# Expert FFN loop: PSUM banks redistributed between up and down projections, and the down stage moved one step later

A Trainium2 kernel in raw Bass, reviewed for correctness before it was run.

## The reference

~~~python
import numpy as np
import jax
import jax.numpy as jnp
def _softmax(x, axis=-1):
    return jax.nn.softmax(x, axis=axis)
def _gelu(x):
    return jax.nn.gelu(x, approximate=True)
def _silu(x):
    return jax.nn.silu(x)
def _sigmoid(x):
    return jax.nn.sigmoid(x)
def _layernorm(x, axis=-1, eps=1e-05):
    m = jnp.mean(x, axis=axis, keepdims=True)
    v = jnp.var(x, axis=axis, keepdims=True)
    return (x - m) / jnp.sqrt(v + eps)
def _scatter_add(tgt, idx, src, axis=0):
    return tgt.at[idx].add(src)
def _segment_sum(src, seg, n):
    return jax.ops.segment_sum(src, seg, n)
kernel_name = 'mk_xattn_ffn_d1_seqx_r8_581a45'
def setup_inputs(seed: int=0):
    np.random.seed(seed)
    _w = jnp.asarray
    def _rec_inputs():
        import jax
        import jax.numpy as jnp
        _rk = jax.random.key(seed)
        x = -0.000125 + 0.9999 * jax.random.normal(jax.random.fold_in(_rk, 1), (16, 128, 256), jnp.float32)
        _lenS = 128 - jax.random.randint(jax.random.fold_in(_rk, 7), (16,), 0, max(1, 128 // 4) + 1, jnp.int32)
        _lenS2 = 128 - jax.random.randint(jax.random.fold_in(_rk, 8), (16,), 0, max(1, 128 // 4) + 1, jnp.int32)
        _ctx_2048P = jax.random.normal(jax.random.fold_in(_rk, 11), (16, 16, 256), jnp.float32)
        _ctx_2048c = jax.random.dirichlet(jax.random.fold_in(_rk, 511), 0.3 * jnp.ones((16,), jnp.float32), (16, 128))
        _ctx_2048t = jnp.einsum('bsk,bkd->bsd', _ctx_2048c, _ctx_2048P)
        _ctx_2048t = _ctx_2048t * jax.lax.rsqrt(jnp.mean(jnp.square(_ctx_2048t)) + 1e-12) * 0.953939
        ctx_2048 = -1.52775e-05 + 0.999936 * (_ctx_2048t + 0.3 * jax.random.normal(jax.random.fold_in(_rk, 611), (16, 128, 256), jnp.float32))
        return (x, ctx_2048)
    x, ctx_2048 = _rec_inputs()
    def _L0_xattn_setup():
        import jax, jax.numpy as jnp
        import numpy as np
        B, DIM1, DIM2, LATENT, T = (16, 128, 128, 64, 256)
        LN_EPS = 1e-05
        key = jax.random.key(seed)
        ks = jax.random.split(key, 8)
        def xavier(k, shape):
            fan_out, fan_in = shape
            std = float(np.sqrt(2.0 / (fan_in + fan_out)))
            return jax.random.normal(k, shape, dtype=jnp.float32) * std
        return {'input1': jax.random.normal(ks[0], (B, DIM1, T), dtype=jnp.float32), 'input2': jax.random.normal(ks[1], (B, DIM2, T), dtype=jnp.float32), 'theta_w': xavier(ks[2], (LATENT, DIM2)), 'theta_b': jnp.zeros((LATENT,), jnp.float32), 'phi_w': xavier(ks[3], (LATENT, DIM1)), 'phi_b': jnp.zeros((LATENT,), jnp.float32), 'g_w': xavier(ks[4], (LATENT, DIM1)), 'g_b': jnp.zeros((LATENT,), jnp.float32), 'ln_gamma': jnp.ones((LATENT, T), jnp.float32), 'ln_beta': jnp.zeros((LATENT, T), jnp.float32), 'out_w': xavier(ks[5], (DIM2, LATENT)), 'out_b': jnp.zeros((DIM2,), jnp.float32)}
    _L0_xattn_all = _L0_xattn_setup()
    _L0_xattn_in = {k: v for k, v in _L0_xattn_all.items() if k in ('theta_w', 'theta_b', 'phi_w', 'phi_b', 'g_w', 'g_b', 'ln_gamma', 'ln_beta', 'out_w', 'out_b')}
    del _L0_xattn_all
    def _L0_ffn_setup():
        import jax, jax.numpy as jnp
        import numpy as np
        DIM = 256
        INTER = 176
        E = 16
        TOPK = 4
        G = 4
        TOPK_G = 2
        N_SHARED = 2
        SHARED_INTER = N_SHARED * INTER
        ROUTE_SCALE = 1.0
        def _moe_forward(x, Wg, W1, W3, W2, Ws1, Ws3, Ws2):
            B, S, D = x.shape
            xt = x.reshape(-1, D)
            T = xt.shape[0]
            scores = jax.nn.softmax(xt @ Wg.T, axis=-1)
            sg = scores.reshape(T, G, E // G)
            group_scores = sg.max(axis=-1)
            gidx = jax.lax.top_k(group_scores, TOPK_G)[1]
            gmask = jax.nn.one_hot(gidx, G, dtype=jnp.float32).sum(axis=1) > 0
            masked = jnp.where(gmask[:, :, None], sg, -jnp.inf).reshape(T, E)
            topi = jax.lax.top_k(masked, TOPK)[1]
            weights = jnp.take_along_axis(scores, topi, axis=1) * ROUTE_SCALE
            combine = jnp.zeros((T, E), xt.dtype).at[jnp.arange(T)[:, None], topi].add(weights)
            h = jax.nn.silu(jnp.einsum('td,eid->eti', xt, W1)) * jnp.einsum('td,eid->eti', xt, W3)
            expert_out = jnp.einsum('eti,edi->etd', h, W2)
            y = jnp.einsum('etd,te->td', expert_out, combine)
            z = jax.nn.silu(xt @ Ws1.T) * (xt @ Ws3.T) @ Ws2.T
            return (y + z).reshape(B, S, D)
        key = jax.random.key(seed)
        ks = jax.random.split(key, 8)
        s = 0.02
        x = jax.random.normal(ks[0], (1, 256, DIM), dtype=jnp.float32)
        Wg = jax.random.normal(ks[1], (E, DIM), dtype=jnp.float32) * s
        W1 = jax.random.normal(ks[2], (E, INTER, DIM), dtype=jnp.float32) * s
        W3 = jax.random.normal(ks[3], (E, INTER, DIM), dtype=jnp.float32) * s
        W2 = jax.random.normal(ks[4], (E, DIM, INTER), dtype=jnp.float32) * s
        Ws1 = jax.random.normal(ks[5], (SHARED_INTER, DIM), dtype=jnp.float32) * s
        Ws3 = jax.random.normal(ks[6], (SHARED_INTER, DIM), dtype=jnp.float32) * s
        Ws2 = jax.random.normal(ks[7], (DIM, SHARED_INTER), dtype=jnp.float32) * s
        return {'x': x, 'Wg': Wg, 'W1': W1, 'W3': W3, 'W2': W2, 'Ws1': Ws1, 'Ws3': Ws3, 'Ws2': Ws2}
    _L0_ffn_all = _L0_ffn_setup()
    _L0_ffn_in = {k: v for k, v in _L0_ffn_all.items() if k in ('Wg', 'W1', 'W3', 'W2', 'Ws1', 'Ws3', 'Ws2')}
    del _L0_ffn_all
    return {'x': x, 'ctx_2048': ctx_2048, 'L0_xattn_theta_w': _L0_xattn_in['theta_w'], 'L0_xattn_theta_b': _L0_xattn_in['theta_b'], 'L0_xattn_phi_w': _L0_xattn_in['phi_w'], 'L0_xattn_phi_b': _L0_xattn_in['phi_b'], 'L0_xattn_g_w': _L0_xattn_in['g_w'], 'L0_xattn_g_b': _L0_xattn_in['g_b'], 'L0_xattn_ln_gamma': _L0_xattn_in['ln_gamma'], 'L0_xattn_ln_beta': _L0_xattn_in['ln_beta'], 'L0_xattn_out_w': _L0_xattn_in['out_w'], 'L0_xattn_out_b': _L0_xattn_in['out_b'], 'L0_ffn_Wg': _L0_ffn_in['Wg'], 'L0_ffn_W1': _L0_ffn_in['W1'], 'L0_ffn_W3': _L0_ffn_in['W3'], 'L0_ffn_W2': _L0_ffn_in['W2'], 'L0_ffn_Ws1': _L0_ffn_in['Ws1'], 'L0_ffn_Ws3': _L0_ffn_in['Ws3'], 'L0_ffn_Ws2': _L0_ffn_in['Ws2']}
def reference(x, ctx_2048, L0_xattn_theta_w, L0_xattn_theta_b, L0_xattn_phi_w, L0_xattn_phi_b, L0_xattn_g_w, L0_xattn_g_b, L0_xattn_ln_gamma, L0_xattn_ln_beta, L0_xattn_out_w, L0_xattn_out_b, L0_ffn_Wg, L0_ffn_W1, L0_ffn_W3, L0_ffn_W2, L0_ffn_Ws1, L0_ffn_Ws3, L0_ffn_Ws2):
    import jax
    import jax.numpy as jnp
    def _L0_xattn_ref(input1, input2, theta_w, theta_b, phi_w, phi_b, g_w, g_b, ln_gamma, ln_beta, out_w, out_b):
        import jax, jax.numpy as jnp
        import numpy as np
        B, DIM1, DIM2, LATENT, T = (16, 128, 128, 64, 256)
        LN_EPS = 1e-05
        theta_x = jnp.einsum('ld,bdt->btl', theta_w, input2) + theta_b
        phi_x = jnp.einsum('ld,bdt->blt', phi_w, input1) + phi_b[:, None]
        scores = jnp.einsum('btl,bls->bts', theta_x, phi_x)
        p = jax.nn.softmax(scores, axis=-1)
        g_x = jnp.einsum('ld,bdt->btl', g_w, input1) + g_b
        t_x = jnp.einsum('bts,bsl->blt', p, g_x)
        mu = jnp.mean(t_x, axis=(1, 2), keepdims=True)
        var = jnp.var(t_x, axis=(1, 2), keepdims=True)
        h = (t_x - mu) * jax.lax.rsqrt(var + LN_EPS) * ln_gamma + ln_beta
        h = jax.nn.relu(h)
        w_t = jnp.einsum('ol,blt->bot', out_w, h) + out_b[None, :, None]
        return w_t + input2
    def _L0_ffn_ref(x, Wg, W1, W3, W2, Ws1, Ws3, Ws2):
        import jax, jax.numpy as jnp
        import numpy as np
        DIM = 256
        INTER = 176
        E = 16
        TOPK = 4
        G = 4
        TOPK_G = 2
        N_SHARED = 2
        SHARED_INTER = N_SHARED * INTER
        ROUTE_SCALE = 1.0
        def _moe_forward(x, Wg, W1, W3, W2, Ws1, Ws3, Ws2):
            B, S, D = x.shape
            xt = x.reshape(-1, D)
            T = xt.shape[0]
            scores = jax.nn.softmax(xt @ Wg.T, axis=-1)
            sg = scores.reshape(T, G, E // G)
            group_scores = sg.max(axis=-1)
            gidx = jax.lax.top_k(group_scores, TOPK_G)[1]
            gmask = jax.nn.one_hot(gidx, G, dtype=jnp.float32).sum(axis=1) > 0
            masked = jnp.where(gmask[:, :, None], sg, -jnp.inf).reshape(T, E)
            topi = jax.lax.top_k(masked, TOPK)[1]
            weights = jnp.take_along_axis(scores, topi, axis=1) * ROUTE_SCALE
            combine = jnp.zeros((T, E), xt.dtype).at[jnp.arange(T)[:, None], topi].add(weights)
            h = jax.nn.silu(jnp.einsum('td,eid->eti', xt, W1)) * jnp.einsum('td,eid->eti', xt, W3)
            expert_out = jnp.einsum('eti,edi->etd', h, W2)
            y = jnp.einsum('etd,te->td', expert_out, combine)
            z = jax.nn.silu(xt @ Ws1.T) * (xt @ Ws3.T) @ Ws2.T
            return (y + z).reshape(B, S, D)
        return _moe_forward(x, Wg, W1, W3, W2, Ws1, Ws3, Ws2)
    x = x + _L0_xattn_ref(_layernorm(x, axis=-1), ctx_2048, L0_xattn_theta_w, L0_xattn_theta_b, L0_xattn_phi_w, L0_xattn_phi_b, L0_xattn_g_w, L0_xattn_g_b, L0_xattn_ln_gamma, L0_xattn_ln_beta, L0_xattn_out_w, L0_xattn_out_b)
    x = x + _L0_ffn_ref(_layernorm(x, axis=-1), L0_ffn_Wg, L0_ffn_W1, L0_ffn_W3, L0_ffn_W2, L0_ffn_Ws1, L0_ffn_Ws3, L0_ffn_Ws2)
    return x
_drawn_inputs = setup_inputs
def setup_inputs(seed=0):
    import zlib
    import numpy as np
    out = dict(_drawn_inputs(seed))
    spreads = {'L0_xattn_theta_b': (0.0, 0.1),
     'L0_xattn_phi_b': (0.0, 2.0),
     'L0_xattn_g_b': (0.0, 0.1),
     'L0_xattn_ln_gamma': (1.0, 0.2),
     'L0_xattn_ln_beta': (0.0, 0.1),
     'L0_xattn_out_b': (0.0, 0.534)}
    factors = {'L0_ffn_Wg': 8.0,
     'L0_ffn_W1': 8.0,
     'L0_ffn_W3': 8.0,
     'L0_ffn_W2': 8.0,
     'L0_ffn_Ws1': 4.418,
     'L0_ffn_Ws3': 4.368,
     'L0_ffn_Ws2': 4.372}
    for name, (base, spread) in spreads.items():
        noise = np.random.default_rng([zlib.crc32(name.encode()), seed]).standard_normal(out[name].shape)
        drawn = base * np.exp(spread * noise) if base else spread * noise
        out[name] = jnp.asarray(drawn.astype(out[name].dtype))
    for name, factor in factors.items():
        out[name] = (out[name] * factor).astype(out[name].dtype)
    return out
~~~

## The kernel before

This version passed the check below.

Parts that the change does not touch are left out, as marked.

~~~python
from contextlib import ExitStack
import numpy as np
import concourse.bass as bass
from concourse import mybir
ALU = mybir.AluOpType
ACT = mybir.ActivationFunctionType
AX = mybir.AxisListType
F32 = mybir.dt.float32
F16 = mybir.dt.float16
I32 = mybir.dt.int32
U32 = mybir.dt.uint32
P = 128
B = 16
T = 256
L = 64
NE = 16
NU = NE + 2
NF = 176
FA, FB = P, NF - P
FZ = P - 2 * FB
NG = 4
TOPG = 2
TOPK = 4
EPS = 1e-5
WS = 64.0
REGION = B * P + P
NT = (B * P * TOPK + NE * (P - 1)) // P + 1
NT += -NT % 8
SLOTS = NE * REGION
# ... lines 30 to 32 left out
WU = W13 + W2
WH = WU // 2
ROW32 = T + 2 * NE
ROW = 2 * ROW32
TOKENS = B * P
COLS = {}
# ... lines 39 to 44 left out
NCOLS = _at
SMALL = COLS["outw"][1] - COLS["thw"][0]
def build(nc, x, ctx_in, params, halves, w_in, out):
    scatter_rows = nc.dram_tensor("slot_rows", (SLOTS + P + 1, ROW32), F32, kind="Internal").ap()
    ranked = nc.dram_tensor("ranked", ((TOPK + 1) * TOKENS + P, T), F32, kind="Internal").ap()
    with ExitStack() as stack:
        def sb(name, shape, dt=F32):
            return stack.enter_context(nc.sbuf_tensor(name, shape, dt))
        def sem(name):
            return stack.enter_context(nc.semaphore(name))
        def span(at, n):
            return slice(at, at + n) if isinstance(at, int) else bass.ds(at, n)
        def wait(eng, s, n):
# ... lines 58 to 74 left out
        rows_all = rows32[:, :].bitcast(F16)
        def tails(of, n):
            return of.rearrange("p (b c) -> p b c", c=ROW32)[:, :, T:ROW32].rearrange("p b (e two) -> p b e two", two=2)[:, :, :, n]
        xT_all = sb("xT_all", [P, B * 4 * P], F16)
# ... lines 79 to 106 left out
        Q = 4
# ... lines 108 to 153 left out
        hid = sb("hid", [P, 2, NF])
        hh = sb("hh", [P, 2, 2 * NF], F16)
        hT = sb("hT", [P, 2, 3 * P], F16)
        RING = 4
        YR = 4
        MR = 8
        _at = [0]
        def reuse(n):
            _at[0] += n
            assert _at[0] <= B * T
            return ctx_all[:, _at[0] - n:_at[0]]
        meta = reuse(MR * 2)
        xT = reuse(MR * 2 * P).bitcast(F16).rearrange("p (j k t) -> p j k t", j=MR, k=4)
        y_sb = reuse(YR * T).rearrange("p (j c) -> p j c", j=YR)
        CB = 4
        def part(n, k):
            at = 2 * WU + (n * TOPK + k) * 2 * CB * T
            return w[:, at:at + 2 * CB * T].bitcast(F32)
        def pair(m):
            return meta[:, 2 * m:2 * m + 1], meta[:, 2 * m + 1:2 * m + 2].bitcast(U32)
        bank = [stack.enter_context(nc.psum_tensor(f"bank{i}", [P, 512], F32)) for i in range(8)]
        TP, GP, SP_, PT, TS, HO, XB, LB = [b[:, :] for b in bank]
        XB16 = XB.bitcast(F16)[:, 0:4 * P]
        ctx_in_s = [sem("ctx_in0"), sem("ctx_in1")]
        par_in, wst_in0, wst_in1 = sem("par_in"), sem("wst_in0"), sem("wst_in1")
        x_in = [sem(f"x_in{i}") for i in range(4)]
        wst_in = [wst_in0, wst_in1]
        names = ("stat_done aggr_done r1_eps r1_done small_hi small_lo base_set xn_ready xhi_ready xlo_ready "
                 "hrlo_ready xc_ready th_mm ph_mm thph_ready g_mm g_ready s_mm max_ready "
                 "p_ready pt_mm pt_ready rs_ready t_mm tx_ready ts_done ta_done tmv_ready st_mm gmv_done lvar_ready "
                 "v_done rs_done hc_done hpre_ready ht_mm hr_ready o_mm xr_ready st2_done mv2_ready "
                 "xn2_ready hi_ready lo_ready xt_mm xt_ready l_mm lg_ready wh_ready wl_ready "
                 "route_max route_z route_e route_sum route_recip route_score group_max group_cmp group_eq group_before "
                 "group_rank group_chosen mask_mult masked top_values top_four top_replaced chosen_diff chosen rank_scan "
                 "rank one_hot weights_set slots slots_by_rank slots_sum dest_set sel_ready pre_mm pre_read "
                 "slot_ready scattered zero_set counts_ready "
                 "table_v tab_set tab_mm table_ready tails_in out_written acc_v meta_set").split()
        S = {n: sem(n) for n in names}
        part_in = [sem(f"part_in{n}") for n in range(B // CB)]
        acc_done = sem("acc_done")
        FFN = "xt_mm xt_ready up_mm silu_ready h_ready hhi_ready hlo_ready ht_mm hT_ready dn_mm y_ready".split()
        SH = {n: sem(f"sh_{n}") for n in FFN}
        EX = {n: sem(f"ex_{n}") for n in FFN}
        LAG = {"hlo_ready": 3, "hT_ready": 4}
        RS = {n: [sem(f"ex_{n}{m}") for m in range(RING)] for n in LAG}
        def ring_count(name, t, rel=None):
            if isinstance(t, int):
                return 16 * (t // RING + 1) + (16 if t % RING >= RING - LAG[name] else 0)
            m = rel % RING
            return 4 * (t - m) + 16 + (16 if m >= RING - LAG[name] else 0)
        y_out = [sem(f"y_out{m}") for m in range(YR)]
        xt_in = [sem(f"xt_in{m}") for m in range(MR)]
        meta_in = [sem(f"meta_in{m}") for m in range(RING)]
        FIRST = 8
        STEPS = B + 5
        B1 = 11
        S_UNROLL = 5
        POOL_LAG = 11
        PACED = 10
        AFTER_COUNT = 5
        R1_WAITS = {0: 1, 4: 2, 7: 4}
        def pipeline(eng, step, shared_step, between=None):
            between = between or (lambda stage, n: None)
            for s in range(FIRST):
                step(s, s % 4)
                between("A", s)
            with eng.Fori(FIRST, B - 3, 4) as i:
                for v in range(4):
# ... lines 222 to 226 left out
        def shared_units(eng, shared_step, first, last, unroll, between):
# ... lines 228 to 235 left out
            for u in range(2):
                shared_step(last, u, first, last)
                between("S", 2 * last + u)
        def tile(s, v, lag, part, count=B):
            if not isinstance(s, int) or 0 <= s - lag < count:
                part(s - lag, (v - lag) % 4)
        def group(s, v, lag, part):
            if (v - lag) % 4 == 0 and (not isinstance(s, int) or 0 <= s - lag < B - 4):
                part(s - lag)
        LONG = 3 * MR
        assert (NT - 2 * RING) % LONG == 0 and NT % MR == 0 and 2 * RING == MR
        def expert_pipeline(eng, step, lags=3, body=MR):
            for s in range(2 * RING):
                step(s, s, None)
            with eng.Fori(2 * RING, NT - body + 1, body) as i:
                for v in range(body):
                    if v % RING == 0:
                        r = eng.snap(4 * (i + v) + 16)
                    step(i + v, v, r)
            for s in range(NT, NT + lags):
                step(s, s % MR + MR, None)
        def load_four(eng, ap, top):
            _, values = nc.values_load_multi_w_load_instructions(
                ap, engines=(eng.engine,), min_val=0, max_val=top,
                skip_runtime_bounds_check_because="made on the chip from counts of tokens, within the bounds for any input")
            return values
        class TileValues:
            def __init__(self, eng, table, top):
                self.eng, self.table, self.top, self.of = eng, table, top, {}
            def load(self, t, at):
                self.of.update(zip(range(at, at + 4), load_four(self.eng, self.table[0:1, span(t, 4)], self.top)))
        def has(s, lag):
            return not isinstance(s, int) or 0 <= s - lag < NT
        def shared(n, lag, first, last):
            return not isinstance(n, int) or 2 * first <= n - lag < 2 * last
        U, H, Y = [TP, GP], [SP_, PT], [TS, HO, XB, LB]
        X16 = [b.bitcast(F16)[:, 0:4 * P] for b in (XB, LB)]
        H16 = [h.bitcast(F16)[:, 0:3 * P] for h in H]
        block = stack.enter_context(nc.Block())
        @block.sync
        def _(sp):
            xv = x.rearrange("b p t -> p b t")
            cv = ctx_in.rearrange("b p t -> p b t")
            x3 = x_all[:, :].rearrange("p (b t) -> p b t", t=T)
            c3 = ctx_all[:, :].rearrange("p (b t) -> p b t", t=T)
            sp.dma_start(x3[:, 0:4, :], xv[:, 0:4, :]).then_inc(x_in[0], 16)
            sp.dma_start(par[:, :], params).then_inc(par_in, 16)
            sp.dma_start(c3[:, 0:4, :], cv[:, 0:4, :]).then_inc(ctx_in_s[0], 16)
            sp.dma_start(hal[:, :], halves).then_inc(par_in, 16)
            for n in range(1, 4):
                sp.dma_start(x3[:, 4 * n:4 * n + 4, :], xv[:, 4 * n:4 * n + 4, :]).then_inc(x_in[n], 16)
# ... lines 287 to 306 left out
            def load_tile(t, m, r):
                if not isinstance(t, int) or t >= MR:
                    sp.wait_ge(EX["up_mm"], t - MR + 1)
                sp.dma_start_transpose(xT[:, m, :, :], scatter_rows[bass.ds(r, P), 0:T].bitcast(F16)).then_inc(xt_in[m], 16)
            for t in range(MR):
                if t % 4 == 0:
                    first = load_four(sp, row_i[:, t:t + 4], SLOTS)
# ... lines 314 to 319 left out
            for m in range(YR):
                sp.wait_ge(y_out[m], 16 * NT // YR)
            rv = ranked[TOKENS:(TOPK + 1) * TOKENS, :].rearrange("(k b p) t -> k p b t", k=TOPK, p=P)
            ov = out.rearrange("b p t -> p b t")
# ... lines 324 to 332 left out
        def _(act):
            A = nc.scalar.activation
            act.wait_ge(par_in, 32)
            def weights_high(s, u):
                j = u % 2
                act.wait_ge(wst_in[j], 8 * s + 16 - 8 * j)
                A(w[:, span(s * WU, WH)], wst[:, j, :], ACT.Copy, scale=WS).then_inc(S["wh_ready"], 1)
            def theta_phi(b, u):
                j = u % 2
# ... lines 342 to 344 left out
                A(th[:, j, :], TP[0:L, 0:T], ACT.Identity, bias=c("thb", L))
                A(ph[:, j, :], TP[0:L, T:2 * T], ACT.Identity, bias=c("phb", L), scale=1 / WS).then_inc(S["thph_ready"], 1)
            def exps(b, u):
                j = u % 2
# ... lines 349 to 355 left out
            def copy_pT(b, u):
                j = u % 2
                act.wait_ge(S["pt_mm"], b + 1)
                wait(act, S["t_mm"], b - 1)
                A(pT[:, j, :], PT, ACT.Copy).then_inc(S["pt_ready"], 1)
            def relu(b, u):
                j = u % 2
                act.wait_ge(S["ht_mm"], b + 1)
                wait(act, S["o_mm"], b - 1)
                A(hr16[0:L, j, 0, :], HO[0:L, 0:T], ACT.Relu).then_inc(S["hr_ready"], 1)
            def high(b, u):
                j = u % 2
                act.wait_ge(S["xn2_ready"], b + 1)
                A(rows_all[:, span(b * ROW, T)], xn2[:, j, :], ACT.Copy).then_inc(S["hi_ready"], 1)
            def normalise(b, u):
                xs = x_all[:, span(b * T, T)]
                by, off = r1[:, span(b, 1)], nb1[:, span(b, 1)]
                if isinstance(b, int) and b in R1_WAITS:
                    act.wait_ge(S["r1_done"], R1_WAITS[b])
                wait(act, S["g_mm"], b - 1)
                wait(act, S["ph_mm"], b - 1)
                own_wait(act)
                A(xn16[:, u % 2, 0, :], xs, ACT.Identity, scale=by, bias=off).then_inc(S["xhi_ready"], 1)
                wait(act, S["xlo_ready"], b - 1)
                own_wait(act)
                A(xn[:, u % 2, :], xs, ACT.Identity, scale=by, bias=off).then_inc(S["xn_ready"], 1)
            def copy_xT(b, u):
                act.wait_ge(S["xt_mm"], b + 1)
                A(xT_all[:, span(b * 4 * P, 4 * P)], XB16, ACT.Copy).then_inc(S["xt_ready"], 1)
            def route_exp(b0):
                act.wait_ge(S["route_z"], b0 + 4)
                A(qe[:, :], qz[:, :], ACT.Exp).then_inc(S["route_e"], 4)
            def step(s, v):
                tile(s, v, 2, exps)
                tile(s, v, 5, copy_xT)
                tile(s, v, 1, theta_phi)
                tile(s, v, 2, copy_pT)
                tile(s, v, 3, relu)
                tile(s, v, 4, high)
                tile(s, v, 0, normalise)
                tile(s, v, 2, weights_high, count=NU)
                group(s, v, 8, route_exp)
            def gate(G, n, j):
                act.wait_ge(G["up_mm"], n + 1)
                A(silu[:, j, :], U[j][:, 0:NF], ACT.Silu, scale=1 / WS).then_inc(G["silu_ready"], 1)
            def hidden_high(G, n, j):
                act.wait_ge(G["h_ready"], n + 1)
                wait(act, G["ht_mm"], n - 1)
                A(hh[:, j, 0:NF], hid[:, j, :], ACT.Copy).then_inc(G["hhi_ready"], 1)
            def sstep(b, u, first, last):
                n = 2 * b + u
                if shared(n, 0, first, last):
                    gate(SH, n, u)
                if shared(n, 1, first, last):
                    act.wait_ge(SH["ht_mm"], n)
                    wait(act, SH["dn_mm"], n - 2)
                    A(hT[:, 1 - u, :], H16[1 - u], ACT.Copy).then_inc(SH["hT_ready"], 1)
                if shared(n, 0, first, last):
                    hidden_high(SH, n, u)
            def between(stage, n):
                if stage == "R":
                    route_exp(B - Q)
            pipeline(act, step, sstep, between)
            flat = scatter_rows.rearrange("r c -> (r c)")
            pairs = TileValues(act, pair_i, SLOTS * ROW32 + T + 2 * NE)
            def load_pair(step_v):
                m = step_v % MR
                at = flat[bass.ds(pairs.of[step_v], P * ROW32)].rearrange("(p c) -> p c", c=ROW32)
                act.dma_start(meta[:, 2 * m:2 * m + 2], at[:, 0:2]).then_inc(meta_in[m % RING], 16)
            def estep(s, step_v, r):
                v = step_v % RING
                k = (v + 1) % 2
                if has(s, 1):
                    gate(EX, s - 1, k)
                if has(s, 4):
                    t = s - 4
                    m = (step_v - 4) % YR
                    wait(act, y_out[m], 4 * (t - m))
                    act.wait_ge(meta_in[m], 4 * (t - m) + 16)
                    act.wait_ge(EX["dn_mm"], t + 1)
                    A(y_sb[:, m, :], Y[m][:, 0:T], ACT.Copy, scale=pair((step_v - 4) % MR)[0]).then_inc(EX["y_ready"], 1)
                if has(s, 0) and step_v % 4 == 0:
                    pairs.load(s, step_v)
                if has(s, 1):
                    hidden_high(EX, s - 1, k)
                if has(s, 0):
                    load_pair(step_v)
            act.wait_ge(S["tails_in"], 16 * (NE + 1))
            act.wait_ge(S["scattered"], 16 * B * TOPK)
            act.wait_ge(S["table_ready"], 1)
            expert_pipeline(act, estep, 4)
            shared_units(act, sstep, B1, B, 1, lambda stage, n: None)
        @block.tensor
        def _(pe):
            mm, tr = nc.tensor.matmul, nc.tensor.transpose
            ident = c("ident")
            pe.wait_ge(par_in, 32)
            pe.wait_ge(S["small_lo"], 1)
            def wparts(to, name, of, rows=P):
                for n, (wpart, part) in enumerate(((0, 0), (0, 1), (1, 0))):
                    i = mm(to, small(name, wpart, rows), of[:, part, :], start=n == 0, stop=n == 2)
                return i
            def theta(b, u):
                if isinstance(b, int) and b in (0, 4):
                    pe.wait_ge(ctx_in_s[b // 4], 16)
                wait(pe, S["thph_ready"], b)
                mm(TP[0:L, 0:T], c("thw"), ctx_all[:, span(b * T, T)], start=True, stop=True).then_inc(S["th_mm"], 1)
            def phi(b, u):
                pe.wait_ge(S["xlo_ready"], b + 1)
                wparts(TP[0:L, T:2 * T], "phw", xn16[:, u % 2, :, :]).then_inc(S["ph_mm"], 1)
            def project_g(b, u):
                pe.wait_ge(S["xlo_ready"], b + 1)
                wait(pe, S["g_ready"], b)
                for h in range(2):
                    for n, (wpart, part) in enumerate(((0, 0), (0, 1), (1, 0))):
                        i = mm(GP[:, h * L:(h + 1) * L], xn16[:, u % 2, part, h * P:(h + 1) * P], small("gw", wpart),
                               start=n == 0, stop=n == 2)
                i.then_inc(S["g_mm"], 1)
            def scores(b, u):
# ... lines 475 to 477 left out
                for h in range(2):
                    i = mm(SP_[:, h * T:(h + 1) * T], th[:, j, h * P:(h + 1) * P], ph[:, j, :], start=True, stop=True)
                i.then_inc(S["s_mm"], 1)
            def transpose_p(b, u):
# ... lines 482 to 484 left out
                for h in range(2):
                    for k in range(2):
                        i = tr(PT[:, k * T + h * P:k * T + h * P + P], p_sb[:, j, h * T + k * P:h * T + k * P + P], ident)
                i.then_inc(S["pt_mm"], 1)
            def attend(b, u):
# ... lines 490 to 498 left out
            def mean_all(b, u):
                j = u % 2
                pe.wait_ge(S["tmv_ready"], b + 1)
                mm(TS[:, 2 * L:2 * L + 2], c("mean"), tmv[:, j, :], start=True, stop=True).then_inc(S["st_mm"], 1)
            def transpose_h(b, u):
                j = u % 2
# ... lines 505 to 510 left out
            def project_out(b, u):
                j = u % 2
                pe.wait_ge(S["hrlo_ready"], b + 1)
                wparts(HO[:, T:2 * T], "outw", hr16[:, j, :, :], L + 1).then_inc(S["o_mm"], 1)
            def transpose_rows(b, u):
                pe.wait_ge(S["lo_ready"], b + 1)
# ... lines 517 to 530 left out
            def count(b0):
                pe.wait_ge(S["sel_ready"], b0 + 4)
                pe.wait_ge(S["lg_ready"], min(b0 + AFTER_COUNT, B) if isinstance(b0, int) else b0 + AFTER_COUNT)
                for u in range(4):
                    for v in range(u + 1):
# ... lines 536 to 540 left out
            def step(s, v):
# ... lines 542 to 552 left out
                tile(s, v, 2, attend)
            def up(done, j, xt, wcol):
                for k in range(2):
                    for wpart, part in ((0, 0), (0, 1), (1, 0)):
# ... lines 557 to 559 left out
            def transpose_hidden(done, j):
                tr(H16[j][:, 0:P], hh[:, j, 0:FA], ident16)
                tr(H16[j][:, P:2 * P], hh[:, j, FA - FZ:NF + FB], ident16)
                tr(H16[j][:, 2 * P:3 * P], hh[:, j, NF + FB:2 * NF], ident16).then_inc(done, 1)
            def down(done, j, y, wcol, start, stop):
                at = wcol + 2 * UP1
                parts = ((0, FA, at), (2, FA, at), (1, P, at + T), (0, FA, at + WH), (1, FZ + FB, at + WH + T))
# ... lines 567 to 570 left out
            def sstep(b, u, first, last):
                n = 2 * b + u
                if isinstance(b, int) and b < 2:
                    if n == 0:
                        pe.wait_ge(S["wl_ready"], 2)
                    for name in (("thph_ready",), ("g_ready", "p_ready"), ("pt_ready", "gmv_done"), ())[n]:
                        pe.wait_ge(S[name], B)
                if shared(n, 0, first, last):
                    wait(pe, SH["h_ready"], n - 1)
                    up(SH["up_mm"], u, lambda k: xT_all[:, span((b * 4 + k) * P, P)], u * WU)
                if shared(n, 1, first, last):
                    pe.wait_ge(SH["hlo_ready"], n)
                    wait(pe, SH["hT_ready"], n - 2)
                    transpose_hidden(SH["ht_mm"], 1 - u)
                if shared(n, 2, first, last):
                    if u == 0:
                        wait(pe, SH["y_ready"], b - 1)
                    pe.wait_ge(SH["hT_ready"], n - 1)
                    down(SH["dn_mm"], u, Y[0], u * WU, start=u == 0, stop=u == 1)
            def transpose_table():
                pe.wait_ge(S["tab_set"], 1)
                for n in range(3):
                    i = tr(LB[0:1, 256 + n * NT:256 + (n + 1) * NT], tab[0:NT, n:n + 1], ident[0:NT, 0:NT])
                i.then_inc(S["tab_mm"], 1)
            def between(stage, n):
                if stage == "S" and n == 4:
                    count(B - Q)
                if stage == "S" and n == 7:
                    transpose_table()
            pipeline(pe, step, sstep, between)
            pe.wait_ge(S["table_ready"], 1)
            pe.wait_ge(S["wl_ready"], NU)
            pe.wait_ge(SH["y_ready"], B1)
            for name in ("xr_ready", "xt_ready", "pre_read"):
                pe.wait_ge(S[name], B)
            weights = TileValues(pe, exp_i, (NU - 1) * WU)
            def estep(s, step_v, r):
                v = step_v % RING
                def ready(name, lag):
                    t = s - lag
                    pe.wait_ge(RS[name][(v - lag) % RING], ring_count(name, t) if r is None else r)
                if r is not None and step_v == 0 or r is None and s == NT:
                    weights.load(s - 4, step_v - 4)
                if has(s, 0) and step_v % 4 == 0:
                    weights.load(s, step_v)
                if has(s, 4):
                    ready("hT_ready", 4)
                    down(EX["dn_mm"], v % 2, Y[v], weights.of[step_v - 4], start=True, stop=True)
                if has(s, 3):
                    ready("hlo_ready", 3)
                    transpose_hidden(EX["ht_mm"], 1 - v % 2)
                if has(s, 0):
                    m = step_v % MR
                    pe.wait_ge(xt_in[m], 2 * (s - m) + 16)
                    wait(pe, EX["h_ready"], s - 1)
                    up(EX["up_mm"], v % 2, lambda q: xT[:, m, q, :], weights.of[step_v])
            expert_pipeline(pe, estep, 4, LONG)
            pe.wait_ge(EX["y_ready"], NT)
            shared_units(pe, sstep, B1, B, 1, lambda stage, n: None)
        @block.vector
        def _(dve):
            V = nc.vector
            rows3 = lambda a, n: a[:, :].rearrange("p (q e) -> p q e", e=n)
            def stats1(n):
                dve.wait_ge(x_in[n], 16)
                for b in range(4 * n, 4 * n + 4):
                    V.bn_stats(st1[:, b, :], x_all[:, b * T:(b + 1) * T]).then_inc(S["stat_done"], 1)
                for b in range(4 * n, 4 * n + 4):
                    dve.wait_ge(S["stat_done"], b + 1)
                    V.bn_aggr(mv1[:, b, :], st1[:, b, :]).then_inc(S["aggr_done"], 1)
            V.memset(pad_rows[:, :], 0.0).then_inc(S["meta_set"], 1)
            V.memset(hr16[L:L + 1, :, 0, :], 1.0)
            V.memset(hr16[L:L + 1, :, 1, :], 0.0)
            stats1(0)
            dve.wait_ge(par_in, 32)
            for name, lag in LAG.items():
                for m in range(RING - lag, RING):
                    dve.sem_inc(RS[name][m], 16)
            dve.wait_ge(S["meta_set"], 1)
            V.tensor_copy(tails(pad_rows[:, :].bitcast(I32), 1), c("pad").unsqueeze(2).broadcast_to([P, 1, NE])).then_inc(S["zero_set"], 1)
            small32 = par[:, small_at:small_at + SMALL]
            V.tensor_scalar(small16[:, 0, :], small32, WS, None, ALU.mult).then_inc(S["small_hi"], 1)
            V.tensor_copy(base[:, :], c("base")).then_inc(S["base_set"], 1)
            dve.wait_ge(S["small_hi"], 1)
            V.scalar_tensor_tensor(small16[:, 1, :], small32, WS, small16[:, 0, :], ALU.mult, ALU.subtract).then_inc(S["small_lo"], 1)
            def relu_low(b, u):
                dve.wait_ge(S["hr_ready"], b + 1)
                V.scalar_tensor_tensor(hr16[0:L, u % 2, 1, :], HO[0:L, 0:T], 0.0, hr16[0:L, u % 2, 0, :], ALU.max, ALU.subtract).then_inc(S["hrlo_ready"], 1)
            def values(b, u):
                j = u % 2
                dve.wait_ge(S["g_mm"], b + 1)
                wait(dve, S["t_mm"], b - 1)
                V.scalar_tensor_tensor(g_sb[:, j, :], GP[:, 0:2 * L], 1 / WS, c("gb"), ALU.mult, ALU.add).then_inc(S["g_ready"], 1)
            def row_max(b, u):
                j = u % 2
                dve.wait_ge(S["s_mm"], b + 1)
                wait(dve, S["p_ready"], b - 1)
                V.tensor_reduce(nmax[:, j, :], SP_.rearrange("p (h t) -> p h t", h=2), AX.X, ALU.max, negate=True).then_inc(S["max_ready"], 1)
            def recip(b, u):
                j = u % 2
                dve.wait_ge(S["p_ready"], b + 1)
                V.reciprocal(rsum[:, j, :], psums[:, j, :]).then_inc(S["rs_ready"], 1)
            def attended(b, u):
                j = u % 2
                dve.wait_ge(S["rs_ready"], b + 1)
                dve.wait_ge(S["t_mm"], b + 1)
                V.tensor_tensor(tx[:, j, :].rearrange("p (h l) -> p h l", h=2), TS[:, 0:2 * L].rearrange("p (h l) -> p h l", h=2),
                                rsum[:, j, :].unsqueeze(2).broadcast_to([P, 2, L]), ALU.mult).then_inc(S["tx_ready"], 1)
            def latent_stats(b, u):
# ... lines 680 to 690 left out
            def latent_all(b, u):
                dve.wait_ge(S["st_mm"], b + 1)
                V.tensor_copy(gmv[:, u % 2, :], TS[:, 2 * L:2 * L + 2]).then_inc(S["gmv_done"], 1)
            def latent_var(b, u):
                j = (u + 1) % 2
                dve.wait_ge(S["gmv_done"], b + 1)
                wait(dve, S["rs_done"], b - 1)
                V.scalar_tensor_tensor(mvar[:, j, 2:3], gmv[:, u % 2, 0:1], gmv[:, u % 2, 0:1], gmv[:, u % 2, 1:2],
                                       ALU.mult, ALU.subtract, reverse1=True).then_inc(S["lvar_ready"], 1)
            def latent_centre(b, u):
                j = u % 2
# ... lines 702 to 708 left out
            def residual(b, u):
                dve.wait_ge(S["o_mm"], b + 1)
                dve.wait_ge(S["xc_ready"], b + 1)
                xs = x_all[:, span(b * T, T)]
                V.scalar_tensor_tensor(xs, HO[:, T:2 * T], 1 / WS, xs, ALU.mult, ALU.add).then_inc(S["xr_ready"], 1)
            def stats2(b, u):
                dve.wait_ge(S["xr_ready"], b + 1)
# ... lines 716 to 728 left out
            def logits(b, u):
                dve.wait_ge(S["l_mm"], b + 1)
                V.tensor_scalar(lg[:, u * NE:(u + 1) * NE], LB[:, u * NE:(u + 1) * NE], 1 / WS, None, ALU.mult).then_inc(S["lg_ready"], 1)
            def weights_low(s, u):
                j = u % 2
# ... lines 734 to 825 left out
            def slots(b0):
# ... lines 827 to 829 left out
                dve.wait_ge(S["slots"], b0 + 4)
                V.tensor_tensor(base[:, :], base[:, :], LB[:, 128:128 + NE], ALU.add).then_inc(S["pre_read"], 4)
            def slots_by_rank(b0):
                dve.wait_ge(S["slots"], b0 + 4)
# ... lines 834 to 874 left out
                group(s, v, 9, mask_mult)
                group(s, v, 10, token_weights)
                group(s, v, 10, destinations)
                group(s, v, 10, slots_sum)
                tile(s, v, 4, normalise2)
                group(s, v, 9, mask_add)
                tile(s, v, 5, logits)
                group(s, v, 10, slots_out)
                group(s, v, 9, top_values)
                tile(s, v, 2, recip)
                group(s, v, 9, top_four)
                tile(s, v, 3, relu_low)
                group(s, v, 8, route_max)
                group(s, v, 9, top_replace)
                group(s, v, 8, route_less_max)
            def hidden(G, n, j):
                dve.wait_ge(G["silu_ready"], n + 1)
                V.scalar_tensor_tensor(hid[:, j, :], U[j][:, NF:UP1], 1 / WS, silu[:, j, :], ALU.mult, ALU.mult).then_inc(G["h_ready"], 1)
            def hidden_low(G, n, j, done, by):
                dve.wait_ge(G["hhi_ready"], n + 1)
                V.tensor_tensor(hh[:, j, NF:NF + FB], hid[:, j, FA:NF], hh[:, j, FA:NF], ALU.subtract)
                V.tensor_tensor(hh[:, j, NF + FB:2 * NF], hid[:, j, 0:FA], hh[:, j, 0:FA], ALU.subtract).then_inc(done, by)
            tv = [0]
            def link(i):
                tv[0] += 1
                i.then_inc(S["table_v"], 1)
                dve.wait_ge(S["table_v"], tv[0])
            def count_tokens():
                dve.wait_ge(S["pre_read"], B)
                V.tensor_tensor(cnt_i[:, :], base[:, :], c("base"), ALU.subtract).then_inc(S["counts_ready"], 1)
            def count_tiles():
                V.memset(ones_e[:, :], 1.0)
                link(V.scalar_tensor_tensor(nt_i[:, :], base[:, :], float(P - 1), c("base"), ALU.add, ALU.subtract))
# ... lines 908 to 924 left out
            def tile_table():
                dve.wait_ge(S["tab_mm"], 1)
                V.tensor_copy(tab_i[:, :], LB[0:1, 256:256 + 3 * NT]).then_inc(S["table_ready"], 1)
            b0 = B - Q
            def between(stage, n):
# ... lines 930 to 961 left out
                    slots(b0)
                    count_tokens()
                elif n == 5:
                    slots_by_rank(b0)
                    slots_sum(b0)
                    slots_out(b0)
                elif n == 6:
                    count_tiles()
                    tile_expert()
                    tile_row()
                elif n == 8:
                    tile_table()
            def sstep(b, u, first, last):
                n = 2 * b + u
                if shared(n, 0, first, last):
                    hidden(SH, n, u)
                if isinstance(b, int) and first == 0:
                    between("S", n)
                if shared(n, 0, first, last):
                    hidden_low(SH, n, u, SH["hlo_ready"], 1)
                if u == 1 and shared(n, 2, first, last):
                    dve.wait_ge(SH["dn_mm"], n - 1)
                    xs = x_all[:, span((b - 1) * T, T)]
                    V.scalar_tensor_tensor(xs, Y[0][:, 0:T], 1 / WS, xs, ALU.mult, ALU.add).then_inc(SH["y_ready"], 1)
            pipeline(dve, step, sstep, lambda stage, n: stage in ("A", "R") and between(stage, n))
            def estep(s, step_v, r):
                v = step_v % RING
                k = (v + 1) % 2
                if has(s, 2):
                    hidden_low(EX, s - 2, v % 2, RS["hlo_ready"][(v - 2) % RING], 16)
                if has(s, 3):
                    dve.wait_ge(EX["ht_mm"], s - 2)
                    wait(dve, EX["dn_mm"], s - 4)
                    V.tensor_copy(hT[:, k, :], H16[k]).then_inc(RS["hT_ready"][(v - 3) % RING], 16)
                if has(s, 1):
                    hidden(EX, s - 1, k)
            expert_pipeline(dve, estep)
            def add_part(n, k):
                xs = x_all[:, CB * n * T:CB * (n + 1) * T]
                if k == 0:
                    dve.wait_ge(part_in[n], 16 * TOPK)
                else:
                    dve.wait_ge(S["acc_v"], n * (TOPK - 1) + k)
                V.scalar_tensor_tensor(xs, part(n, k), 1 / WS, xs, ALU.mult, ALU.add).then_inc(*((S["acc_v"], 1) if k < TOPK - 1 else (acc_done, 1)))
            def adds(stage, n):
                if 2 * B1 + 5 <= n < 2 * B:
                    add_part((n - 2 * B1 - 5) // TOPK, (n - 2 * B1 - 5) % TOPK)
            shared_units(dve, sstep, B1, B, B - B1, adds)
            dve.wait_ge(SH["y_ready"], B)
            for n in range(B // CB):
                for k in range(TOPK):
# ... lines 1013 to 1015 left out
        def _(pool):
            G = nc.gpsimd
# ... lines 1018 to 1055 left out
            def scatter_to(k):
                def part(b, u):
                    n = (b - PACED) * TOPK + k - 2
                    if n > 0:
                        pool.wait_ge(SH["up_mm"], min(n, 2 * B1))
                    if u == 0:
                        pool.wait_ge(S["slot_ready"], b + 4)
# ... lines 1063 to 1082 left out
            def place_tile(t, m):
                pool.wait_ge(EX["y_ready"], t + 1)
                own_wait(pool)
                G.indirect_dma_start(ranked, bass.IndirectOffsetOnAxis(ap=pair(m)[1], axis=0),
                                     y_sb[:, m % YR, :], None, bounds_check=(TOPK + 1) * TOKENS - 1, oob_is_err=False).then_inc(y_out[m % YR], 16)
            for t in range(MR):
                place_tile(t, t)
# ... lines 1090 to 1092 left out
def constants():
# ... lines 1094 to 1096 left out
    return {
# ... lines 1098 to 1101 left out
        "carry": tile(np.tile(np.arange(NE) > 0, 4)),
# ... lines 1103 to 1108 left out
def kernel(x, ctx_2048, L0_xattn_theta_w, L0_xattn_theta_b, L0_xattn_phi_w, L0_xattn_phi_b, L0_xattn_g_w,
# ... lines 1110 to 1120 left out
    consts.update({
        "gamma": latent(L0_xattn_ln_gamma), "beta": latent(L0_xattn_ln_beta),
        "gb": np.broadcast_to(np.tile(f(L0_xattn_g_b), 2), (P, 2 * L)),
# ... lines 1124 to 1142 left out
    args = [nc.dram_tensor(n, a.shape, mybir.dt.from_np(a.dtype), kind="ExternalInput").ap() for n, a in arrays.items()]
    out = nc.dram_tensor("out_dram", (B, P, T), F32, kind="ExternalOutput").ap()
# ... lines 1145 to 1148 left out
~~~

## The change

The change lets TensorE run further ahead in the expert pipeline. It gives the up projection four PSUM banks (`U = [TP, GP, XB, LB]`) and the down projection two (`Y = [TS, HO]`), so `up` waits for the hidden product of four tiles earlier instead of two. The down projection and the copy of its result move from lag 4 to lag 5. The ring semaphores' starting values, the metadata semaphores and the preloaded expert offsets are adapted to the longer lag.

~~~diff
--- before.py
+++ after.py
@@ -193,18 +193,20 @@
         acc_done = sem("acc_done")
         FFN = "xt_mm xt_ready up_mm silu_ready h_ready hhi_ready hlo_ready ht_mm hT_ready dn_mm y_ready".split()
         SH = {n: sem(f"sh_{n}") for n in FFN}
         EX = {n: sem(f"ex_{n}") for n in FFN}
-        LAG = {"hlo_ready": 3, "hT_ready": 4}
+        LAG = {"hlo_ready": 3, "hT_ready": 5}
         RS = {n: [sem(f"ex_{n}{m}") for m in range(RING)] for n in LAG}
+        def ring_start(name, m):
+            return 16 * ((m + LAG[name]) // RING)
         def ring_count(name, t, rel=None):
             if isinstance(t, int):
-                return 16 * (t // RING + 1) + (16 if t % RING >= RING - LAG[name] else 0)
+                return 16 * (t // RING + 1) + ring_start(name, t % RING)
             m = rel % RING
-            return 4 * (t - m) + 16 + (16 if m >= RING - LAG[name] else 0)
+            return 4 * (t - m) + 16 + ring_start(name, m)
         y_out = [sem(f"y_out{m}") for m in range(YR)]
         xt_in = [sem(f"xt_in{m}") for m in range(MR)]
-        meta_in = [sem(f"meta_in{m}") for m in range(RING)]
+        meta_in = [sem(f"meta_in{m}") for m in range(MR)]
         FIRST = 8
         STEPS = B + 5
         B1 = 11
         S_UNROLL = 5
@@ -267,9 +269,9 @@
         def has(s, lag):
             return not isinstance(s, int) or 0 <= s - lag < NT
         def shared(n, lag, first, last):
             return not isinstance(n, int) or 2 * first <= n - lag < 2 * last
-        U, H, Y = [TP, GP], [SP_, PT], [TS, HO, XB, LB]
+        U, H, Y = [TP, GP, XB, LB], [SP_, PT], [TS, HO]
         X16 = [b.bitcast(F16)[:, 0:4 * P] for b in (XB, LB)]
         H16 = [h.bitcast(F16)[:, 0:3 * P] for h in H]
         block = stack.enter_context(nc.Block())
         @block.sync
@@ -394,19 +396,19 @@
                 tile(s, v, 4, high)
                 tile(s, v, 0, normalise)
                 tile(s, v, 2, weights_high, count=NU)
                 group(s, v, 8, route_exp)
-            def gate(G, n, j):
+            def gate(G, n, j, m):
                 act.wait_ge(G["up_mm"], n + 1)
-                A(silu[:, j, :], U[j][:, 0:NF], ACT.Silu, scale=1 / WS).then_inc(G["silu_ready"], 1)
+                A(silu[:, j, :], U[m][:, 0:NF], ACT.Silu, scale=1 / WS).then_inc(G["silu_ready"], 1)
             def hidden_high(G, n, j):
                 act.wait_ge(G["h_ready"], n + 1)
                 wait(act, G["ht_mm"], n - 1)
                 A(hh[:, j, 0:NF], hid[:, j, :], ACT.Copy).then_inc(G["hhi_ready"], 1)
             def sstep(b, u, first, last):
                 n = 2 * b + u
                 if shared(n, 0, first, last):
-                    gate(SH, n, u)
+                    gate(SH, n, u, u)
                 if shared(n, 1, first, last):
                     act.wait_ge(SH["ht_mm"], n)
                     wait(act, SH["dn_mm"], n - 2)
                     A(hT[:, 1 - u, :], H16[1 - u], ACT.Copy).then_inc(SH["hT_ready"], 1)
@@ -420,31 +422,34 @@
             pairs = TileValues(act, pair_i, SLOTS * ROW32 + T + 2 * NE)
             def load_pair(step_v):
                 m = step_v % MR
                 at = flat[bass.ds(pairs.of[step_v], P * ROW32)].rearrange("(p c) -> p c", c=ROW32)
-                act.dma_start(meta[:, 2 * m:2 * m + 2], at[:, 0:2]).then_inc(meta_in[m % RING], 16)
+                act.dma_start(meta[:, 2 * m:2 * m + 2], at[:, 0:2]).then_inc(meta_in[m], 16)
             def estep(s, step_v, r):
                 v = step_v % RING
                 k = (v + 1) % 2
                 if has(s, 1):
-                    gate(EX, s - 1, k)
-                if has(s, 4):
-                    t = s - 4
-                    m = (step_v - 4) % YR
+                    gate(EX, s - 1, k, (v - 1) % RING)
+                if has(s, 5):
+                    t = s - 5
+                    m = (step_v - 5) % YR
                     wait(act, y_out[m], 4 * (t - m))
-                    act.wait_ge(meta_in[m], 4 * (t - m) + 16)
+                    p = (step_v - 5) % MR
+                    act.wait_ge(meta_in[p], 2 * (t - p) + 16)
                     act.wait_ge(EX["dn_mm"], t + 1)
-                    A(y_sb[:, m, :], Y[m][:, 0:T], ACT.Copy, scale=pair((step_v - 4) % MR)[0]).then_inc(EX["y_ready"], 1)
+                    A(y_sb[:, m, :], Y[m % 2][:, 0:T], ACT.Copy, scale=pair(p)[0]).then_inc(EX["y_ready"], 1)
                 if has(s, 0) and step_v % 4 == 0:
                     pairs.load(s, step_v)
                 if has(s, 1):
                     hidden_high(EX, s - 1, k)
                 if has(s, 0):
+                    if not isinstance(s, int):
+                        act.wait_ge(y_out[v], 4 * (s - MR - v) + 16)
                     load_pair(step_v)
             act.wait_ge(S["tails_in"], 16 * (NE + 1))
             act.wait_ge(S["scattered"], 16 * B * TOPK)
             act.wait_ge(S["table_ready"], 1)
-            expert_pipeline(act, estep, 4)
+            expert_pipeline(act, estep, 5)
             shared_units(act, sstep, B1, B, 1, lambda stage, n: None)
         @block.tensor
         def _(pe):
             mm, tr = nc.tensor.matmul, nc.tensor.transpose
@@ -609,23 +614,25 @@
                 def ready(name, lag):
                     t = s - lag
                     pe.wait_ge(RS[name][(v - lag) % RING], ring_count(name, t) if r is None else r)
                 if r is not None and step_v == 0 or r is None and s == NT:
+                    weights.load(s - 8, step_v - 8)
                     weights.load(s - 4, step_v - 4)
                 if has(s, 0) and step_v % 4 == 0:
                     weights.load(s, step_v)
-                if has(s, 4):
-                    ready("hT_ready", 4)
-                    down(EX["dn_mm"], v % 2, Y[v], weights.of[step_v - 4], start=True, stop=True)
+                if has(s, 5):
+                    ready("hT_ready", 5)
+                    wait(pe, EX["y_ready"], s - 6)
+                    down(EX["dn_mm"], (v - 5) % 2, Y[(v - 5) % 2], weights.of[step_v - 5], start=True, stop=True)
                 if has(s, 3):
                     ready("hlo_ready", 3)
                     transpose_hidden(EX["ht_mm"], 1 - v % 2)
                 if has(s, 0):
                     m = step_v % MR
                     pe.wait_ge(xt_in[m], 2 * (s - m) + 16)
-                    wait(pe, EX["h_ready"], s - 1)
-                    up(EX["up_mm"], v % 2, lambda q: xT[:, m, q, :], weights.of[step_v])
-            expert_pipeline(pe, estep, 4, LONG)
+                    wait(pe, EX["h_ready"], s - 3)
+                    up(EX["up_mm"], v, lambda q: xT[:, m, q, :], weights.of[step_v])
+            expert_pipeline(pe, estep, 5, LONG)
             pe.wait_ge(EX["y_ready"], NT)
             shared_units(pe, sstep, B1, B, 1, lambda stage, n: None)
         @block.vector
         def _(dve):
@@ -642,11 +649,12 @@
             V.memset(hr16[L:L + 1, :, 0, :], 1.0)
             V.memset(hr16[L:L + 1, :, 1, :], 0.0)
             stats1(0)
             dve.wait_ge(par_in, 32)
-            for name, lag in LAG.items():
-                for m in range(RING - lag, RING):
-                    dve.sem_inc(RS[name][m], 16)
+            for name in LAG:
+                for m in range(RING):
+                    if ring_start(name, m):
+                        dve.sem_inc(RS[name][m], ring_start(name, m))
             dve.wait_ge(S["meta_set"], 1)
             V.tensor_copy(tails(pad_rows[:, :].bitcast(I32), 1), c("pad").unsqueeze(2).broadcast_to([P, 1, NE])).then_inc(S["zero_set"], 1)
             small32 = par[:, small_at:small_at + SMALL]
             V.tensor_scalar(small16[:, 0, :], small32, WS, None, ALU.mult).then_inc(S["small_hi"], 1)
@@ -886,11 +894,11 @@
                 tile(s, v, 3, relu_low)
                 group(s, v, 8, route_max)
                 group(s, v, 9, top_replace)
                 group(s, v, 8, route_less_max)
-            def hidden(G, n, j):
+            def hidden(G, n, j, m):
                 dve.wait_ge(G["silu_ready"], n + 1)
-                V.scalar_tensor_tensor(hid[:, j, :], U[j][:, NF:UP1], 1 / WS, silu[:, j, :], ALU.mult, ALU.mult).then_inc(G["h_ready"], 1)
+                V.scalar_tensor_tensor(hid[:, j, :], U[m][:, NF:UP1], 1 / WS, silu[:, j, :], ALU.mult, ALU.mult).then_inc(G["h_ready"], 1)
             def hidden_low(G, n, j, done, by):
                 dve.wait_ge(G["hhi_ready"], n + 1)
                 V.tensor_tensor(hh[:, j, NF:NF + FB], hid[:, j, FA:NF], hh[:, j, FA:NF], ALU.subtract)
                 V.tensor_tensor(hh[:, j, NF + FB:2 * NF], hid[:, j, 0:FA], hh[:, j, 0:FA], ALU.subtract).then_inc(done, by)
@@ -973,9 +981,9 @@
                     tile_table()
             def sstep(b, u, first, last):
                 n = 2 * b + u
                 if shared(n, 0, first, last):
-                    hidden(SH, n, u)
+                    hidden(SH, n, u, u)
                 if isinstance(b, int) and first == 0:
                     between("S", n)
                 if shared(n, 0, first, last):
                     hidden_low(SH, n, u, SH["hlo_ready"], 1)
@@ -993,9 +1001,9 @@
                     dve.wait_ge(EX["ht_mm"], s - 2)
                     wait(dve, EX["dn_mm"], s - 4)
                     V.tensor_copy(hT[:, k, :], H16[k]).then_inc(RS["hT_ready"][(v - 3) % RING], 16)
                 if has(s, 1):
-                    hidden(EX, s - 1, k)
+                    hidden(EX, s - 1, k, (v - 1) % RING)
             expert_pipeline(dve, estep)
             def add_part(n, k):
                 xs = x_all[:, CB * n * T:CB * (n + 1) * T]
                 if k == 0:
~~~

## The check

The check is the build for the chip, then a run in the instruction-level simulator with its race detector on. The run must end, and the outputs must be finite and agree with the reference within bounds. The ways it can end:

A. it passes
B. a data race: two accesses to the same memory (SBUF, PSUM or DRAM) that nothing orders, a PSUM bank conflict among them
C. a semaphore race: a wait that different increments can meet, or an increment or clear that is not ordered with a wait and can change what the wait sees
D. deadlock or hang: instructions wait on each other for ever, whether the build finds the cycle, the simulator stops, or the run times out
E. NaN or inf turns up in an output or on the way
F. wrong values: finite, but they differ from the reference by more than the check allows
G. a read of memory that was never written or still holds another tile's data, or an access out of bounds
H. the build refuses the kernel: no space, an operand or instruction that the hardware rules do not allow, or a check of the builder such as low-precision accumulation
I. the chip stops the program with an error

## The review, before the run

NT is 80: (8192 + 2032)//128 + 1. The PE loop covers tiles 8..79 in three trips of 24, the other engines in trips of 8. Every body is a multiple of 8, so `step_v` and `s` agree modulo 8.

**U banks.** `up(s)` writes `U[s%4]`, last used by tile s-4. `wait(pe, EX["h_ready"], s - 3)` means hidden(s-4) is done. That product followed `silu_ready`, so the ACT read is done too. `gate` and `hidden` index `(v - 1) % RING`, which is tile s-1. XB and LB are now first written at steps 2 and 3. PE has already waited for `table_ready`, `xt_ready` and `pre_read`, and `count` waited for all of `lg_ready`. The table copy, routing reads and transposed-row copies are therefore finished.

**silu, two slots.** The old `h_ready >= s-1` in `up` also protected `silu`, and that cover is gone. ACT itself closes it. `hidden_high(t-1)` waits for `h_ready >= t` before ACT reaches `gate(t)` in the next step, so hidden(t-2) has read its slot.

**hid, hh, hT.** `hidden(t)` follows `hidden_low(t-1)`, whose `hhi_ready` wait covers the ACT reader of tile t-2. `hh` keeps its `ht_mm` wait. The hT copy of tile s-3 waits `dn_mm >= s-4`, which is down(s-5), the previous user of that slot.

**H banks.** PE transposes tile s-3 over tile s-5. The same step first waits for `hT_ready` of s-5. This is exact, with no slack left, but sufficient.

**Y banks.** down(s-5) reuses the bank of s-7. `wait(pe, EX["y_ready"], s - 6)` covers it. Writer `(v - 5) % 2` and reader `m % 2` agree in parity.

**Ring counts.** The loop waits r = 4·s0+16 for all four steps. At lag 5 that needs starting values 16, 16, 16, 32 for residues 0..3. `16 * ((m + LAG[name]) // RING)` gives exactly these, and 0, 16, 16, 16 at lag 3. The integer branch uses the same offsets.

**Metadata.** Load t+4 is now issued before the copy of tile t, so four semaphores would have mixed two loads. With eight, `2 * (t - p) + 16` counts each slot separately. The slot used to be protected by the lag-4 copy's `y_out` wait, which now reaches only tile s-9. The new wait, `4 * (s - MR - v) + 16`, names tile s-8: s=8 gives 16 and s=13 gives 32. Tile s-4 has not been copied by then, so no second scatter can contribute to that count. The DMA page of the Trainium skill warns about two transfers sharing one semaphore, and that is avoided here.

**Expert offsets.** At step 0 the keys -8..-1 are loaded, and down uses -5 through -1 in steps 0..4. In the tail, keys 0..7 hold tiles 72..79 and steps 8..12 use 3..7. Three groups of four values are loaded at step 0, against two before. This adds register pressure, but only briefly.

**Progress.** In step s, PE needs DVE's hT(s-5) from step s-2, ACT's y(s-7) from step s-2 and hidden_low(s-3) from DVE step s-1. DVE step s then needs PE's down(s-5) and transpose(s-3), which PE issues before anything that depends on that DVE step. ACT's `y_out` wait needs a scatter released by its own step s-3. No cycle appears. PE and ACT both drain five extra steps, ending with tile 79. The final shared units wait for `EX["y_ready"] >= NT`.

**Capacity and numerics.** Four more semaphores bring the visible total to about 156, under the 256 that the Trainium skill's architecture page gives. No SBUF or PSUM is added. An up output of 352 fp32 columns fits one bank. The arithmetic is unchanged.

The metadata slot reuse in `load_pair` deserves the least trust, followed by register pressure on PE. The first closes by count; the second depends on code that is not shown.

A 87%, B 4%, C 2%, D 2%, E 0.5%, F 1.5%, G 0.5%, H 2%, I 0.5%.

Forecast: A

## The result

The version passed the check.

## An earlier try

An earlier version of this change failed with a semaphore race:

~~~text
SemaphoreRace: Activation (I-1134) waits for semaphore $248 meta_in0 >= 16, which can be met by Activation (I-1091) (incremented it to 16) and also by Activation (I-1130) (incremented it to 32): on hardware the wait may pass after either.
~~~

From that version to this one:

~~~diff
--- before.py
+++ after.py
@@ -199,19 +199,19 @@
         def ring_start(name, m):
             return 16 * ((m + LAG[name]) // RING)
         def ring_count(name, t, rel=None):
             if isinstance(t, int):
                 return 16 * (t // RING + 1) + ring_start(name, t % RING)
             m = rel % RING
             return 4 * (t - m) + 16 + ring_start(name, m)
         y_out = [sem(f"y_out{m}") for m in range(YR)]
         xt_in = [sem(f"xt_in{m}") for m in range(MR)]
-        meta_in = [sem(f"meta_in{m}") for m in range(RING)]
+        meta_in = [sem(f"meta_in{m}") for m in range(MR)]
         FIRST = 8
         STEPS = B + 5
         B1 = 11
         S_UNROLL = 5
         POOL_LAG = 11
         PACED = 10
         AFTER_COUNT = 5
         R1_WAITS = {0: 1, 4: 2, 7: 4}
         def pipeline(eng, step, shared_step, between=None):
@@ -417,31 +417,32 @@
             def between(stage, n):
                 if stage == "R":
                     route_exp(B - Q)
             pipeline(act, step, sstep, between)
             flat = scatter_rows.rearrange("r c -> (r c)")
             pairs = TileValues(act, pair_i, SLOTS * ROW32 + T + 2 * NE)
             def load_pair(step_v):
                 m = step_v % MR
                 at = flat[bass.ds(pairs.of[step_v], P * ROW32)].rearrange("(p c) -> p c", c=ROW32)
-                act.dma_start(meta[:, 2 * m:2 * m + 2], at[:, 0:2]).then_inc(meta_in[m % RING], 16)
+                act.dma_start(meta[:, 2 * m:2 * m + 2], at[:, 0:2]).then_inc(meta_in[m], 16)
             def estep(s, step_v, r):
                 v = step_v % RING
                 k = (v + 1) % 2
                 if has(s, 1):
                     gate(EX, s - 1, k, (v - 1) % RING)
                 if has(s, 5):
                     t = s - 5
                     m = (step_v - 5) % YR
                     wait(act, y_out[m], 4 * (t - m))
-                    act.wait_ge(meta_in[m], 4 * (t - m) + 16)
+                    p = (step_v - 5) % MR
+                    act.wait_ge(meta_in[p], 2 * (t - p) + 16)
                     act.wait_ge(EX["dn_mm"], t + 1)
-                    A(y_sb[:, m, :], Y[m % 2][:, 0:T], ACT.Copy, scale=pair((step_v - 5) % MR)[0]).then_inc(EX["y_ready"], 1)
+                    A(y_sb[:, m, :], Y[m % 2][:, 0:T], ACT.Copy, scale=pair(p)[0]).then_inc(EX["y_ready"], 1)
                 if has(s, 0) and step_v % 4 == 0:
                     pairs.load(s, step_v)
                 if has(s, 1):
                     hidden_high(EX, s - 1, k)
                 if has(s, 0):
                     if not isinstance(s, int):
                         act.wait_ge(y_out[v], 4 * (s - MR - v) + 16)
                     load_pair(step_v)
             act.wait_ge(S["tails_in"], 16 * (NE + 1))
~~~

## Which parts matter

Each of these was run through the same check:

- the change without its part at lines 446 to 618 (from `expert_pipeline(act, estep, 4)`) of the kernel before: was refused by the build ("IndexError: list index out of range /   line 453, in build: @block.tensor /   line 632, in _: expert_pipeline(pe, estep, 5, LONG)")

## Why

The early try shows one place where the change could break, the semaphores of the metadata loads. In `estep` on ScalarE, `load_pair` is the last thing in a step, and the copy into `y_sb` comes before it. At lag 5 the copy of tile 0 stands in step 5, so the load of tile 4 in step 4 precedes it in code. With `meta_in[m % RING]`, both loads raise `meta_in0`. The race report says exactly that: the wait for 16 can be met by the increment to 16 and also by the increment to 32.

At lag 4 the copy of tile 0 stood in step 4, ahead of the load of tile 4, so the four semaphores were enough. Now `meta_in` has `MR` entries, and `act.wait_ge(meta_in[p], 2 * (t - p) + 16)` counts one load per eight tiles. The next load on that semaphore is that of tile t+8, three steps after the copy.

The metadata slot is protected separately. The copy's wait `4 * (t - m)` used to prove that tile s-8 had been scattered; at lag 5 it proves only s-9. The line `act.wait_ge(y_out[v], 4 * (s - MR - v) + 16)` restores it. At s=8 it asks 16, at s=13 it asks 32. Tile s-4 is copied only in step s+1, so no second scatter can meet the same count. Without this line a load could overwrite an offset that the scatter still reads (not run).

The two Y banks need `wait(pe, EX["y_ready"], s - 6)`. The reader of tile s-7 stands in ScalarE's step s-2. The down projection of s-5 otherwise waits for hT of s-5, which, through the `hidden_low` of s-4 that VectorE runs just before that copy, goes back at the latest to `hidden_high` of s-4 in ScalarE's step s-3. That lies before the reader, so the older chain would not order the two. Asking for s-7 instead would leave the last read open (not run).

The four U banks are closed by `wait(pe, EX["h_ready"], s - 3)`, which means the product of tile s-4 is done, and with it the gate's read. XB and LB served other work earlier; `table_ready`, `xt_ready` and `pre_read` are awaited before the loop. ScalarE's own `h_ready` wait in `hidden_high` keeps the two `silu` slots safe.

The ring counts need starts of 16, 16, 16, 32 for `hT_ready`. In the loop, step s0 waits on residue 3 for 4·s0+16. Tile s0-5 brings 16·(s0/4 − 1), and the start of 32 makes up the rest. With a start of 16 the wait would ask for tile s0-1, whose transposes PE issues only in step s0+2: a hang (not run).

The H banks have no slack left: PE writes tile s-3 over s-5 after `ready("hT_ready", 5)` in the same step.

The run without lines 446 to 618 stopped with an IndexError in PE's pipeline. The likely source is the old `Y[v]`: with two banks it fails at v=2, first reached in step 6. It shows that the indexing must change along with `Y`. It says nothing about the new waits or the extra `weights.load(s - 8, step_v - 8)`, which no run tested alone. The bodies of `up` and `down` are printed only in part, that of `wait` not at all.

## On a chip

The pass says nothing about speed or about real DMA completion. The DMA page of the Trainium skill says a hardware-generated DMA posts at once the increments of engines it does not use, so only a full count means landed data; by the code each metadata load now has a semaphore on which that full count is awaited. No run on a chip is shown.

## The review in hindsight

The forecast was right. The deciding step was the metadata count: "Load t+4 is now issued before the copy of tile t, so four semaphores would have mixed two loads." The earlier try failed in just that way. The review also found that the copy's `y_out` wait reaches only tile s-9 and checked the new wait with numbers.

One step was weaker than it looked: "Four more semaphores bring the visible total to about 156, under the 256". That took all 256 as free for this kernel. The race report numbers `meta_in0` as $248. If numbers are handed out in order, eight entries end at $255, the last one, so the real margin may be nil. The build accepted it, and how numbers are assigned is not shown.

The Y-bank paragraph names the right wait but does not say why the older chain through `hT_ready` no longer suffices.

## What to carry to other kernels

When a pipeline stage moves one step later, list every load or write that now precedes it in code, and check whether two of them raise the semaphore it waits on; the earlier try failed on exactly that. A DMA in flight that a wait counts apart from the next one needs its own semaphore, or a proof that the next one on it is issued after its full count has landed. When a list of banks shrinks, follow every index into it on every engine, as the refused build shows.
